# A change to a kernel

A Trainium2 kernel in raw Bass. Each change is traced through the code before it is run; then its result is given, and at the end why.

## The inputs

The reference program's inputs, by name, type and shape:

~~~text
x: float32 [12500, 32]
src: int32 [412500]
dst: int32 [412500]
edge_type_86: int32 [412500]
L0_gnn_attn_w: float32 [64]
L1_gnn_weight: float32 [16, 32, 32]
L1_gnn_w_comp: float32 [86, 16]
L1_gnn_self_loop_weight: float32 [32, 32]
L1_gnn_A1_w: float32 [32, 32]
L1_gnn_A1_b: float32 [32]
L1_gnn_A2_w: float32 [32, 32]
L1_gnn_A2_b: float32 [32]
L1_gnn_rel_emb: float32 [86, 32]
~~~

## The kernel

This version passes the check below. Parts that the changes do not touch are left out, as marked.

~~~python
from contextlib import ExitStack
import concourse.bass as bass
from concourse import mybir
fp32 = mybir.dt.float32
bf16 = mybir.dt.bfloat16
u32 = mybir.dt.uint32
ALU = mybir.AluOpType
ACT = mybir.ActivationFunctionType
AX = mybir.AxisListType
P = 128
N, D, E = 12500, 32, 412500
RELS, BASES = 86, 16
J = 98
NP = P * J
K = 62
GROUPS = 52
T = K * GROUPS
EP = P * T
EB = 512
NEB = EP // EB
SB = 14
SH = SB // 2
PAIRS = GROUPS // 2
F0 = D + 2
W0 = D + 3
RP = RELS // 2
HD = D // 2
W1 = D + 1 + HD
CN = 2 * D + RELS
JC = 2 * GROUPS
CHUNKS = 7
TB = 3
JQ = J // CHUNKS
WC = RELS * D + CN
PB = 512 // D
BIG = 1.0e38
FAR = 4.0e6
SLOPE = 0.01
EPS = 1e-5
assert E <= EP and T * (P - 1) < E and N <= NP and EP % EB == 0 and J % SB == 0
class Order:
    def __init__(self, engine, sem):
        self.engine, self.sem, self.base, self.count, self.per = engine, sem, 0, 0, None
    def done(self, ins):
        ins.then_inc(self.sem, 1)
        self.count += 1
        self.engine.wait_ge(self.sem, self.base + self.count)
    def enter(self, iteration, per):
        self.start, self.per = self.count, per
        self.base, self.count = self.start + iteration * per, 0
    def leave(self, iterations):
        assert self.count == self.per, (self.count, self.per)
        self.base, self.count = 0, self.start + iterations * self.per
def build(nc, x, src, dst, etype, attn_w, weight, w_comp, self_w, a1_w, a1_b, a2_w, a2_b, rel_emb, out):
    def dram(name, shape, dt=fp32):
        return nc.dram_tensor(name, shape, dt, kind="Internal").ap()
# ... lines 57 to 71 left out
    with ExitStack() as ctx:
        def sb(name, shape, dt=fp32):
            return ctx.enter_context(nc.sbuf_tensor(name, shape, dt))
        def sem(name):
            return ctx.enter_context(nc.semaphore(name))
        cont = sb("same_dst_as_before", [P, T])
        sdst_e = sb("dst_score_of_edge", [P, JC * D])
        curr = sdst_e[:, :].rearrange("p (j c) -> p j c", c=D)
# ... lines 80 to 95 left out
        wself = sb("self_loop_weights", [D, D])
        wattn = sb("attention_weights", [P, 2 * D])
        ident = sb("identity", [P, P])
# ... lines 99 to 111 left out
        idx = sb("edge_row_index", [P, 2, K], u32)
# ... lines 113 to 116 left out
        prev, cnt, full, thr, cbase, cedge, y0init, mnew, mcar, e1, e2, cneg = (one[:, i:i + 1] for i in range(12))
        ylast = sb("last_y_hat", [P, D])
        odd = sb("even_odd", [P, 2, 2 * K])
# ... lines 120 to 123 left out
        AW = 25800
        arena = sb("arena", [P, AW])
        def view(at, shape, dt=None):
            n = 1
            for s in shape:
# ... lines 129 to 139 left out
        place_at = [0]
        def take(shape, dt=None):
            v = view(place_at[0], shape, dt)
            n = 1
            for size in shape:
                n *= size
            place_at[0] += n
            return v
        srci, eti, dsti, dstf = (view(i * T, [T], dt) for i, dt in enumerate((u32, u32, u32, None)))
        samples = view(4 * T, [NEB])
        junk = sdst_e[:, 0:T]
        blocks = view(4 * T + NEB, [SB, EB])
        par = view(4 * T + NEB, [T, 2])
        rowi = eti
        z0 = view(0, [T])
        place_at[0] = 0
        g0 = view(4 * T + NEB + SB * EB, [2, K, F0])
        r0 = take([2, K, W0])
        b0 = take([K, D + 1])
        e0 = take([K])
        el0 = take([K])
        neg0 = take([K])
        tm0 = take([K])
        m0 = take([2, K + 1])
        d0 = take([2 * K])
        x0 = take([2 * K])
        ct = take([3 * P])
        cy = take([P])
        cn = take([P])
        cd = take([2 * P])
        cf = take([P])
        tb = view(0, [TB, RP * 2, W1])
        place_at[0] = TB * RELS * W1
        hsp = take([J + 1, P], bf16)
        hT = take([TB, P], bf16)
        xs = take([TB, D])
        xc = zeros[:, 0:JQ * D].rearrange("p (j c) -> p j c", c=D)
        sq = zeros[:, JQ * D:2 * JQ * D].rearrange("p (j c) -> p j c", c=D)
        place_at[0] = 0
        g1 = take([2, K, 2 * W1])
        z1 = take([2, K, D])
        m1 = take([K, 2, D])
        r1 = take([2, K, D])
        lg = take([K])
        th = take([K])
        av = take([K])
        aw = take([K, 2])
        pr = h[:, :, :].rearrange("p j c -> p (j c)")[:, 0:K * 2 * (HD + 1)].rearrange(
            "p (k a c) -> p k a c", a=2, c=HD + 1)
        ms = agg[:, :, :].rearrange("p j c -> p (j c)")[:, 0:K * D].rearrange("p (k c) -> p k c", c=D)
        cs = take([2, D])
        cT = take([2, P])
        ct1 = take([2 * P])
        cn1 = take([P])
        ps = ctx.enter_context(nc.psum_tensor("ps", [P, 8, 512], fp32))
        s_in = sem("s_in")
        s_x = sem("s_x")
        s_w = sem("s_w")
        s_pool_init = sem("s_pool_init")
        s_set = sem("s_set")
        s_v = sem("s_v")
        s_dstf = sem("s_dstf")
        s_dst_d = sem("s_dst_d")
        s_prev = sem("s_prev")
        s_last_d = sem("s_last_d")
# ... lines 205 to 222 left out
        s_zero1_d = sem("s_zero1_d")
        s_z0_d = sem("s_z0_d")
        s_z0 = sem("s_z0")
        s_y0init = sem("s_y0init")
        s_idx0 = [sem(f"s_idx0_{i}") for i in range(2)]
        s_g0 = [sem(f"s_g0_{i}") for i in range(2)]
        s_g0_free = sem("s_g0_free")
        s_d0 = sem("s_d0")
        s_x0 = sem("s_x0")
        s_r0 = sem("s_r0")
        s_r0_d = [sem(f"s_r0_d{i}") for i in range(2)]
        s_r0_free = sem("s_r0_free")
        s_cin = sem("s_cin")
        s_ct = sem("s_ct")
        s_cd = sem("s_cd")
        s_cx = sem("s_cx")
        s_cback = sem("s_cback")
        s_cb = sem("s_cb")
        s_crow = sem("s_crow")
# ... lines 242 to 263 left out
        s_yhat_d = sem("s_yhat_d")
        s_z1_d = sem("s_z1_d")
        s_yinit = sem("s_yinit")
        s_idx1 = [sem(f"s_idx1_{i}") for i in range(2)]
        s_g1 = [sem(f"s_g1_{i}") for i in range(2)]
        s_g1_free = sem("s_g1_free")
        s_z1 = [sem(f"s_z1_{i}") for i in range(2)]
        s_odd = [sem(f"s_odd{i}") for i in range(2)]
        s_lg = sem("s_lg")
        s_th = sem("s_th")
        s_r1 = sem("s_r1")
        s_r1_d = [sem(f"s_r1_d{i}") for i in range(2)]
        s_r1_free = sem("s_r1_free")
        s_cs = sem("s_cs")
        s_ctp = sem("s_ctp")
        s_cT = sem("s_cT")
        s_cmm = sem("s_cmm")
        s_curr = sem("s_curr")
        s_agg1 = [sem(f"s_agg1_{i}") for i in range(J // JQ)]
        s_out = sem("s_out")
        s_out_d = sem("s_out_d")
        SEG = -(-J // CHUNKS // TB) * TB
        SEGS = [SEG] * (CHUNKS - 1) + [J - SEG * (CHUNKS - 1)]
# ... lines 287 to 290 left out
        def edges(ap, lo, hi):
            return ap[lo * T:hi * T].rearrange("(p t) -> p t", t=T)
        def nodes(ap, lo, hi):
            return ap[lo * J:hi * J, :].rearrange("(p j) c -> p j c", j=J)
        def spread(ap, shape):
            return ap.unsqueeze(len(ap.shape)).to_broadcast(shape)
        block = ctx.enter_context(nc.Block())
        @block.sync
        def _(sp):
# ... lines 300 to 315 left out
            for b in range(2):
                sp.dma_start(idx[:, b, :], src_c[:, b * K:(b + 1) * K]).then_inc(s_idx0[b], 16)
            sp.wait_ge(s_feat0, 1)
            sp.dma_start(feat0_d.rearrange("(p j) c -> p j c", j=J), agg[:, :, 0:F0]).then_inc(s_feat0_d, 16)
# ... lines 320 to 325 left out
            sp.dma_start(prev[1:P, :], dst_chunks[0:P - 1, T - 1:T],
                         allow_slow_non_contiguous=True).then_inc(s_prev, 16)
            sp.dma_start(last_d.rearrange("(k c) -> k c", c=1),
                         dst_d.rearrange("(k e) c -> k (e c)", e=EB)[:, EB - 1:EB],
                         allow_slow_non_contiguous=True).then_inc(s_last_d, 16)
            sp.wait_ge(s_last_d, 16)
            sp.dma_start(samples, last_d.partition_broadcast(P)).then_inc(s_samples, 16)
# ... lines 333 to 339 left out
            sp.dma_start(a1b[:, D:D + 1], a1_b.rearrange("(a b) -> a b", b=1)).then_inc(s_w, 16)
            sp.dma_start(wself[:, :], self_w).then_inc(s_w, 16)
            for i, (w, bias) in enumerate(((a1_w, a1_b), (a2_w, a2_b))):
                at = RELS * D + i * D
# ... lines 344 to 364 left out
            sp.wait_ge(s_end_d, 32)
            sp.dma_start(start[:, :], end_d[0:NP].rearrange("(p j) -> p j", j=J)).then_inc(s_start, 16)
            row_c = row_d.rearrange("(p t) c -> p (t c)", t=T)
            sp.wait_ge(s_z0_d, 16 * J)
            sp.dma_start(z0, z0_d.rearrange("(p t) c -> p (t c)", t=T)).then_inc(s_z0, 16)
            z1_h = z1_d.rearrange("(p k t) c -> p k (t c)", p=P, t=K // 2)
            r0_c = r0_d.rearrange("(p t) c -> p t c", t=T)
            def store0(b, g, turn):
                sp.wait_ge(s_r0, g + 1)
                sp.dma_start(r0_c[:, bass.ds(g * K, K), :], r0[:, b, :, :]).then_inc(s_r0_d[b], 16)
                sp.wait_ge(s_r0_d[b], 16 * turn)
                sp.sem_inc(s_r0_free, 1)
                sp.dma_start(z1_h[:, bass.ds(g * 2, 2), :], zeros[:, :].unsqueeze(1).to_broadcast([P, 2, K * D // 2])) \
                    .then_inc(s_zero1_d, 16)
            with sp.Fori(0, PAIRS - 1) as it:
                for b in range(2):
                    store0(b, 2 * it + b, it + 1)
                    sp.dma_start(idx[:, b, :], src_c[:, bass.ds((2 * it + b + 2) * K, K)]).then_inc(s_idx0[b], 16)
            for b in range(2):
                store0(b, GROUPS - 2 + b, PAIRS)
            for b in range(2):
                sp.wait_ge(s_g0[b], 16 * K * PAIRS)
                sp.dma_start(idx[:, b, :], row_c[:, b * K:(b + 1) * K]).then_inc(s_idx1[b], 16)
            t_j = table_d.rearrange("(p j r) c -> p j (r c)", j=J, r=RP)
            def store_table(b, n):
                sp.wait_ge(s_ev_act, 6 * n + 12)
                sp.wait_ge(s_ev_dve, 4 * n + 8)
                sp.dma_start(t_j[:, bass.ds(n, 1), :].rearrange("p a c -> p (a c)"),
                             tb[:, b, :, :].rearrange("p r c -> p (r c)")).then_inc(s_tb[b], 16)
            store_table(0, 0)
# ... lines 395 to 408 left out
            def load1(b, at):
                sp.dma_start(z1[:, b, :, :], z1_c[:, bass.ds(at, K), :]).then_inc(s_z1[b], 16)
            def load_odd(b, at):
                sp.dma_start(odd[:, b, :], odd_c[:, bass.ds(at * 2, 2 * K)]).then_inc(s_odd[b], 16)
            def store1(b, g, turn):
                sp.wait_ge(s_r1, g + 1)
                sp.dma_start(r1_c[:, bass.ds(g * K, K), :], r1[:, b, :, :]).then_inc(s_r1_d[b], 16)
                sp.wait_ge(s_r1_d[b], 16 * turn)
                sp.sem_inc(s_r1_free, 1)
            for b in range(2):
                load1(b, b * K)
                load_odd(b, b * K)
            with sp.Fori(0, PAIRS - 1) as it:
                for b in range(2):
                    sp.wait_ge(s_g1[b], 16 * K * (it + 1))
                    sp.dma_start(idx[:, b, :], row_c[:, bass.ds((2 * it + b + 2) * K, K)]).then_inc(s_idx1[b], 16)
                    sp.wait_ge(s_lg, 2 * it + b + 1)
                    load1(b, (2 * it + b + 2) * K)
                    store1(b, 2 * it + b, it + 1)
                    load_odd(b, (2 * it + b + 2) * K)
            for b in range(2):
                store1(b, GROUPS - 2 + b, PAIRS)
            stores = 0
            for q in range(J // JQ):
                sp.wait_ge(s_out, q + 1)
                at = slice(q * JQ, (q + 1) * JQ)
# ... lines 435 to 443 left out
            sp.wait_ge(s_out_d, stores * 16)
            sp.wait_ge(s_zero1_d, 16 * GROUPS)
            sp.wait_ge(s_feat0_d, 16)
            sp.wait_ge(s_sdst_d, 16)
# ... lines 448 to 451 left out
        def _(pool):
            def gather(tile, table, index, done):
                pool.indirect_dma_start(tile, None, table, bass.IndirectOffsetOnAxis(ap=index, axis=0)) \
                    .then_inc(done, 16)
            pool.iota(nid_u[:, :], [[1, J]], base=0, channel_multiplier=J).then_inc(s_pool_init, 1)
            pool.iota(cbase_u[:, :], [[0, 1]], base=0, channel_multiplier=T).then_inc(s_pool_init, 1)
            pool.memset(ident[:, :], 0.0).then_inc(s_pool_init, 1)
            pool.wait_ge(s_pool_init, 3)
            pool.affine_select(out=ident[:, :], in_=ident[:, :], compare_op=ALU.not_equal, fill=1.0,
# ... lines 461 to 482 left out
            with pool.Fori(1, PAIRS) as it:
                for b in range(2):
# ... lines 485 to 487 left out
                    for k in range(K):
                        gather(g0[:, b, k, :], feat0_d, idx[:, b, k:k + 1], s_g0[b])
            def fix(rows, width, all_stored, turn):
                pool.wait_ge(all_stored, GROUPS + 2)
                gather(crow[:, 0:width], rows, cedge_u[:, 0:1], s_crow)
                pool.wait_ge(s_cfix, turn)
                pool.indirect_dma_start(rows, bass.IndirectOffsetOnAxis(ap=cedge_u[:, 0:1], axis=0),
                                        cfix[:, 0:width], None).then_inc(s_cfix_d, 16)
                pool.wait_ge(s_cfix_d, 16 * turn)
            fix(r0_d, W0, s_r0_free, 1)
            for j in range(J):
                gather(agg[:, j, :], r0_d, last[:, j:j + 1], s_agg0[j // JQ])
            pool.wait_ge(s_zero1_d, 16 * GROUPS)
            for j in range(J):
                if j == SEG * (CHUNKS - 2):
# ... lines 503 to 523 left out
        def _(act):
            act.wait_ge(s_sqrt_in, 1)
            act.activation(curr[:, 0:J, :], agg[:, :, 0:D], ACT.Square).then_inc(s_sq, 1)
            act.wait_ge(s_sqrt_in, 2)
            act.activation(rstd[:, :], small[:, :], ACT.Sqrt).then_inc(s_sqrt, 1)
            act.wait_ge(s_pool_init, 4)
            act.activation(identb[:, :], ident[:, :], ACT.Copy).then_inc(s_identb, 1)
            act.wait_ge(s_wps, 1)
            per = 5
            for q in range(0, D, per):
                n = min(per, D - q)
                act.activation(wall[0:D, 0:RELS * D].rearrange("i (r o) -> i o r", o=D)[:, q:q + n, :],
                               ps[0:D, q // per, 0:n * RELS].rearrange("i (o r) -> i o r", r=RELS),
                               ACT.Copy).then_inc(s_wrel, 1)
            act.activation(wall[:, RELS * D + 2 * D:WC], ps[0:D + 1, 7, 0:RELS], ACT.Copy).then_inc(s_wrel, 1)
            with act.Fori(0, GROUPS) as g:
                act.wait_ge(s_d0, g + 1)
                act.activation(x0, d0, ACT.Exp).then_inc(s_x0, 1)
            act.wait_ge(s_cd, 1)
            act.activation(cd[0:D + 1, :], cd[0:D + 1, :], ACT.Exp).then_inc(s_cx, 1)
            act.wait_ge(s_ce, 1)
            act.activation(one[:, 9:11], one[:, 9:11], ACT.Exp).then_inc(s_cex, 1)
            def root(c):
                at = slice(c * JQ, (c + 1) * JQ)
                act.wait_ge(s_sqrt_in, 3 + c)
                act.activation(rstd[:, at], small[:, at], ACT.Sqrt).then_inc(s_sqrt, 1)
            root(0)
            root(1)
            act.sem_inc(s_ev_act, 6)
            def take_transposed(b):
                act.activation(hT[:, b, :], ps[:, 7, 0:2 * P], ACT.Copy).then_inc(s_hT, 1)
            act.wait_ge(s_tp, 1)
            take_transposed(0)
            def slot(n, b):
                act.wait_ge(s_tp, n + 2)
                act.wait_ge(s_pnode, n + 1)
                take_transposed((b + 1) % TB)
                act.wait_ge(s_tb_free, n + 1)
                for q in (0, 2, 4):
                    act.wait_ge(s_pbank, 6 * n + q + 1)
                    act.activation(tb[:, b, q * PB:(q + 1) * PB, 0:D],
                                   ps[:, q, :].rearrange("p (r c) -> p r c", c=D),
                                   ACT.Copy).then_inc(s_ev_act, 1)
                act.wait_ge(s_pnode, n + 2)
                act.activation(xs[:, b, :], ps[:, 6, 0:D], ACT.Copy).then_inc(s_ev_act, 1)
                act.activation(tb[:, b, :, D], ps[:, 6, 2 * D:CN], ACT.Copy).then_inc(s_ev_act, 1)
                act.activation(yhat[:, bass.ds(n, 1), :].rearrange("p a c -> p (a c)"), ps[:, 6, D:2 * D],
                               ACT.Copy).then_inc(s_ev_act, 1)
            for c in range(CHUNKS):
                if 1 <= c < CHUNKS - 1:
                    root(c + 1)
                if c == CHUNKS - 2:
                    act.wait_ge(s_h1, CHUNKS)
                    act.dma_start(h1_d.rearrange("(p j) c -> p j c", j=J), h[:, :, :]).then_inc(s_h1_d, 16)
                with act.Fori(0, SEGS[c] // TB) as it:
                    for u in range(TB):
                        slot(SEG * c + TB * it + u, u)
                for u in range(SEGS[c] % TB):
                    slot(SEG * c + SEGS[c] // TB * TB + u, u)
            act.wait_ge(s_hl, 16 * J)
            with act.Fori(0, GROUPS) as g:
                act.wait_ge(s_lg, g + 1)
                act.activation(th, lg, ACT.Tanh, scale=float(D) ** -0.5).then_inc(s_th, 1)
                for i in range(2):
                    act.activation(cs[:, i, :], curr[:, bass.ds(2 * g + i, 1), :].rearrange("p a c -> p (a c)"),
                                   ACT.Copy).then_inc(s_cs, 1)
                act.wait_ge(s_ctp, g + 1)
                act.activation(cT[0:D, :, :].rearrange("c i p -> c (i p)"), ps[0:D, 4, 0:2 * P],
                               ACT.Copy).then_inc(s_cT, 1)
                act.wait_ge(s_cmm, g + 1)
                act.nop(nofuse=True)
                act.activation(curr[:, bass.ds(2 * g, 2), :].rearrange("p a c -> p (a c)"), ps[:, 5, 0:2 * D],
                               ACT.Copy).then_inc(s_curr, 1)
        @block.tensor
        def _(pe):
            pe.wait_ge(s_w, 160)
            bas = basis.rearrange("b (i o) -> b i o", o=D)
            for q in range(D):
                nc.tensor.matmul(ps[0:D, q // 5, q % 5 * RELS:(q % 5 + 1) * RELS], bas[:, :, q], comp_t[:, :],
                                 start=True, stop=True)
            nc.tensor.matmul(ps[0:D + 1, 7, 0:RELS], a1b[:, :], rel_t[:, :], start=True, stop=True) \
                .then_inc(s_wps, 1)
            pe.wait_ge(s_pool_init, 4)
            pe.wait_ge(s_wrel, 8)
            pe.wait_ge(s_cin, 1)
            for i in range(3):
                ins = nc.tensor.transpose(ps[0:D + 1, 0, i * P:(i + 1) * P], cin[:, i, :], ident[:, :])
            ins.then_inc(s_ct, 1)
            pe.wait_ge(s_cback, 1)
            nc.tensor.transpose(ps[:, 1, 0:D + 1], cn[0:D + 1, :], ident[0:D + 1, 0:D + 1])
            nc.tensor.transpose(ps[:, 1, D + 1:2 * D + 2], cy[0:D + 1, :], ident[0:D + 1, 0:D + 1]) \
                .then_inc(s_cb, 1)
            pe.wait_ge(s_h1, 1)
            pe.wait_ge(s_identb, 1)
            pe.wait_ge(s_wplaced, 9 * 16)
            def transpose_slot(n):
                parts = hsp[:, bass.ds(n, 1), :].rearrange("p a c -> p (a c)")
                for i in range(2):
                    ins = nc.tensor.matmul(ps[:, 7, i * P:(i + 1) * P], parts[:, i * P:(i + 1) * P], identb[:, :],
                                           start=True, stop=True)
                ins.then_inc(s_tp, 1)
            transpose_slot(0)
            pe.nop(nofuse=True).then_inc(s_pnode, 1)
            def slot(n, b):
                pe.wait_ge(s_hT, n + 1)
                pe.nop(nofuse=True)
                transpose_slot(n + 1)
                for q in range(6):
                    if q % 2 == 0:
                        pe.wait_ge(s_ev_act, 6 * n + q // 2 + 1)
                    else:
                        pe.wait_ge(s_ev_dve, 4 * n + q // 2 + 1)
                    cols = min(PB, RELS - q * PB) * D
                    at = slice(q * 512, q * 512 + cols)
                    nc.tensor.matmul(ps[:, q, 0:cols], hT[:, b, 0:P], wa[:, at], start=True, stop=False)
                    nc.tensor.matmul(ps[:, q, 0:cols], hT[:, b, P:2 * P], wb[:, at], start=False, stop=True) \
                        .then_inc(s_pbank, 1)
                pe.wait_ge(s_ev_act, 6 * n + 6)
                at = slice(RELS * D, WC)
                nc.tensor.matmul(ps[:, 6, 0:CN], hT[:, b, 0:P], wa[:, at], start=True, stop=False)
                nc.tensor.matmul(ps[:, 6, 0:CN], hT[:, b, P:2 * P], wb[:, at], start=False, stop=False)
                nc.tensor.matmul(ps[:, 6, 0:CN], ones3[:, :], wbias[:, :], start=False, stop=True) \
                    .then_inc(s_pnode, 1)
            for c in range(CHUNKS):
                pe.wait_ge(s_h1, min(c + 2, CHUNKS))
                with pe.Fori(0, SEGS[c] // TB) as it:
                    for u in range(TB):
                        slot(SEG * c + TB * it + u, u)
                for u in range(SEGS[c] % TB):
                    slot(SEG * c + SEGS[c] // TB * TB + u, u)
            with pe.Fori(0, GROUPS) as g:
                pe.wait_ge(s_cs, 2 * g + 2)
                for i in range(2):
                    ins = nc.tensor.transpose(ps[0:D, 4, i * P:(i + 1) * P], cs[:, i, :], ident[:, :])
                ins.then_inc(s_ctp, 1)
                pe.wait_ge(s_cT, g + 1)
                for i in range(2):
                    ins = nc.tensor.matmul(ps[:, 5, i * D:(i + 1) * D], cT[0:D, i, :], wself[:, :],
                                           start=True, stop=True)
                ins.then_inc(s_cmm, 1)
            pe.wait_ge(s_cin, 2)
            for i in range(2):
                ins = nc.tensor.transpose(ps[0:D, 0, i * P:(i + 1) * P], cin[:, i, 0:D], ident[:, :])
            ins.then_inc(s_ct, 1)
            pe.wait_ge(s_cback, 2)
            nc.tensor.transpose(ps[:, 1, 0:D], cn1[0:D, :], ident[0:D, 0:D]).then_inc(s_cb, 1)
        @block.vector
        def _(v):
            order = Order(v, s_v)
            done = order.done
            pad = e_rest
            v.memset(xt[:, :, :], 0.0)
# ... lines 676 to 686 left out
            roots = [0]
            def layer_norm(at, count, xc, sq, to, square=None):
                sm, wide = small[:, at], [P, count, D]
                done(v.tensor_reduce(sm, xt[:, at, :], AX.X, ALU.add))
# ... lines 691 to 694 left out
                else:
                    v.tensor_tensor(xc, xt[:, at, :], spread(sm, wide), ALU.add).then_inc(s_sqrt_in, 1)
                    v.wait_ge(square, 1)
                done(v.tensor_reduce(sm, sq, AX.X, ALU.add))
# ... lines 699 to 707 left out
            def weighted(half):
                w = wattn[:, half * D:(half + 1) * D].unsqueeze(1).to_broadcast([P, J, D])
                done(v.tensor_tensor(sq0, h0, w, ALU.mult))
# ... lines 711 to 749 left out
            for q in range(J // SH):
                v.wait_ge(s_blk[q % 2], 16 * SH * (q // 2 + 1))
                for i in range(SH):
                    j = q * SH + i
                    ins = v.tensor_scalar(junk[:, 0:EB], blocks[:, j % SB, :], nid[:, j:j + 1], None, ALU.is_le,
                                          ALU.add, accum_out=ccnt[:, j:j + 1])
                    if i < SH - 1:
                        done(ins)
                ins.then_inc(s_blk_used, 1)
                v.wait_ge(s_blk_used, q + 1)
            v.scalar_tensor_tensor(out=end[:, :], in0=kcnt[:, :], scalar=float(EB), in1=ccnt[:, :], op0=ALU.mult,
                                   op1=ALU.add).then_inc(s_end, 1)
            v.wait_ge(s_start, 16)
            done(v.tensor_tensor(nonempty[:, :], start[:, :], end[:, :], ALU.is_lt))
            done(v.tensor_scalar(kcnt[:, :], nonempty[:, :], -FAR, FAR, ALU.mult, ALU.add))
            v.tensor_tensor(scat[:, :], start[:, :], kcnt[:, :], ALU.add)
            v.tensor_scalar(last[:, :], end[:, :], -1.0, 0.0, ALU.add, ALU.max).then_inc(s_nodeidx, 1)
            v.wait_ge(s_z0, 16)
            v.wait_ge(s_y0init, 16)
            v.wait_ge(s_nodeidx, 1)
            done(v.tensor_tensor_scan(sdst_e[:, 0:T], cont[:, :], z0, y0init, ALU.mult, ALU.add))
            v.memset(m0[:, 1, K:K + 1], -BIG).then_inc(s_g0_free, 2)
            v.memset(r0[:, 1, K - 1:K, :], 0.0).then_inc(s_r0_free, 2)
            v.wait_ge(s_r0_free, 2)
            with v.Fori(0, PAIRS) as it:
                order.enter(it, 10)
                for b in range(2):
                    g = 2 * it + b
                    at = bass.ds(g * K, K)
                    v.wait_ge(s_g0[b], 16 * K * (it + 1))
                    v.tensor_scalar(neg0, cont[:, at], BIG, -BIG, ALU.mult, ALU.add)
                    done(v.tensor_tensor(e0, g0[:, b, :, D + 1], sdst_e[:, at], ALU.add))
                    done(v.scalar_tensor_tensor(out=el0, in0=e0, scalar=SLOPE, in1=e0, op0=ALU.mult, op1=ALU.max))
                    v.tensor_copy(m0[:, b, 0:1], m0[:, 1 - b, K:K + 1])
                    done(v.tensor_tensor_scan(m0[:, b, 1:K + 1], neg0, el0, m0[:, 1 - b, K:K + 1], ALU.add, ALU.max))
                    v.tensor_tensor(d0[:, K:2 * K], el0, m0[:, b, 1:K + 1], ALU.subtract)
                    done(v.tensor_tensor(tm0, m0[:, b, 0:K], neg0, ALU.add))
                    v.tensor_tensor(d0[:, 0:K], tm0, m0[:, b, 1:K + 1], ALU.subtract).then_inc(s_d0, 1)
                    v.wait_ge(s_x0, g + 1)
                    v.tensor_tensor(b0, g0[:, b, :, 0:D + 1], spread(x0[:, K:2 * K], [P, K, D + 1]), ALU.mult) \
                        .then_inc(s_g0_free, 1)
                    v.wait_ge(s_g0_free, g + 3)
                    v.wait_ge(s_r0_free, g + 1)
                    v.tensor_copy(r0[:, b, :, D + 2], idx[:, b, :])
                    done(v.tensor_copy(r0[:, b, :, D + 1], m0[:, b, 1:K + 1]))
                    for c in range(D + 1):
                        ins = v.tensor_tensor_scan(r0[:, b, :, c], x0[:, 0:K], b0[:, :, c],
                                                   r0[:, 1 - b, K - 1, c:c + 1], ALU.mult, ALU.add)
                    ins.then_inc(s_r0, 1)
                    v.wait_ge(s_r0, g + 1)
                order.leave(PAIRS)
            F, C = D + 1, P - 1
            tail = r0[:, 1, K - 1, :]
            v.tensor_copy(cin[:, 0, :], tail[:, 0:F])
            v.tensor_copy(cin[:, 1, :], tail[:, F:F + 1].to_broadcast([P, F]))
            v.tensor_scalar(cin[:, 2, :], thr.to_broadcast([P, F]), BIG, -BIG, ALU.mult, ALU.add).then_inc(s_cin, 1)
            v.tensor_scalar(cneg, cont[:, 0:1], BIG, -BIG, ALU.mult, ALU.add)
            v.memset(cd[0:F, :], 0.0)
            v.memset(cy[0:F, 0:1], -BIG)
            v.memset(cn[0:F, 0:1], 0.0)
            v.wait_ge(s_ct, 1)
            done(v.tensor_copy(ct[0:F, :], ps[0:F, 0, 0:3 * P]))
            sums, maxs, negs = (ct[0:F, i * P:i * P + C] for i in range(3))
            done(v.tensor_tensor_scan(cy[0:F, 1:P], negs, maxs, -BIG, ALU.add, ALU.max))
            done(v.tensor_tensor(cf[0:F, 0:C], cy[0:F, 0:C], negs, ALU.add))
            v.tensor_tensor(cd[0:F, 0:C], cf[0:F, 0:C], cy[0:F, 1:P], ALU.subtract)
# ... lines 816 to 834 left out
            v.memset(hsp[:, J, :], 0.0)
            v.wait_ge(s_zero1_d, 16 * GROUPS)
            def finish(q):
                at, wide = slice(q * JQ, (q + 1) * JQ), [P, JQ, D]
# ... lines 839 to 846 left out
                def place(first, count, part):
                    return v.tensor_copy(blocks8[:, :, first:first + count, :],
                                         part.unsqueeze(2).to_broadcast([P, JQ, count, D]))
# ... lines 850 to 859 left out
            def slot(n, b):
                v.wait_ge(s_tb_free, n + 1)
                for q in (1, 3, 5):
                    rels = min(PB, RELS - q * PB)
                    v.wait_ge(s_pbank, 6 * n + q + 1)
                    v.tensor_copy(tb[:, b, q * PB:q * PB + rels, 0:D],
                                  ps[:, q, 0:rels * D].rearrange("p (r c) -> p r c", c=D)).then_inc(s_ev_dve, 1)
                v.wait_ge(s_ev_act, 6 * n + 10)
                v.tensor_copy(tb[:, b, :, D + 1:W1].rearrange("p (r a) c -> p r a c", a=2),
                              xs[:, b, :].rearrange("p (a c) -> p a c", a=2).unsqueeze(1)
                              .to_broadcast([P, RP, 2, HD])).then_inc(s_ev_dve, 1)
            for c in range(CHUNKS):
                if 1 <= c < CHUNKS - 1:
                    finish(c + 1)
                with v.Fori(0, SEGS[c] // TB) as it:
                    for u in range(TB):
                        slot(SEG * c + TB * it + u, u)
                for u in range(SEGS[c] % TB):
                    slot(SEG * c + SEGS[c] // TB * TB + u, u)
            v.wait_ge(s_yinit, 16)
            v.memset(av, 0.0).then_inc(s_g1_free, 2)
            v.memset(r1[:, 1, K - 1:K, :], 0.0).then_inc(s_r1_free, 2)
            v.wait_ge(s_r1_free, 2)
            v.wait_ge(s_g1_free, 2)
            with v.Fori(0, PAIRS) as it:
                order.enter(it, 10)
                for b in range(2):
                    g = 2 * it + b
                    at = bass.ds(g * K, K)
                    v.wait_ge(s_z1[b], 16 * (it + 1))
                    for c in range(D):
                        ins = v.tensor_tensor_scan(z1[:, b, :, c], cont[:, at], z1[:, b, :, c], ylast[:, c:c + 1],
                                                   ALU.mult, ALU.add)
                    done(ins)
                    v.tensor_copy(ylast[:, :], z1[:, b, K - 1, :])
                    v.wait_ge(s_g1[b], 16 * K * (it + 1))
                    v.wait_ge(s_odd[b], 16 * (it + 1))
                    rows = g1[:, b, :, :].rearrange("p k (a c) -> p k a c", a=2)
                    which = odd[:, b, :].rearrange("p (k a) -> p k a", a=2)
                    v.tensor_tensor(pr[:, :, :, HD], rows[:, :, :, D], which, ALU.mult)
                    done(v.tensor_tensor(pr[:, :, :, 0:HD], rows[:, :, :, D + 1:W1],
                                         z1[:, b, :, :].rearrange("p k (a c) -> p k a c", a=2), ALU.mult))
                    v.tensor_reduce(lg, pr.rearrange("p k a c -> p k (a c)"), AX.X, ALU.add).then_inc(s_lg, 1)
                    v.wait_ge(s_th, g + 1)
                    done(v.tensor_scalar(av, th, 0.0, None, ALU.max))
                    done(v.tensor_tensor(aw, which, spread(av, [P, K, 2]), ALU.mult))
                    v.tensor_tensor(m1, rows[:, :, :, 0:D], spread(aw, [P, K, 2, D]), ALU.mult) \
                        .then_inc(s_g1_free, 1)
                    v.wait_ge(s_g1_free, g + 3)
                    done(v.tensor_tensor(ms, m1[:, :, 0, :], m1[:, :, 1, :], ALU.add))
                    v.wait_ge(s_r1_free, g + 1)
                    for c in range(D):
                        ins = v.tensor_tensor_scan(r1[:, b, :, c], cont[:, at], ms[:, :, c],
                                                   r1[:, 1 - b, K - 1, c:c + 1], ALU.mult, ALU.add)
                    ins.then_inc(s_r1, 1)
                    v.wait_ge(s_r1, g + 1)
                order.leave(PAIRS)
            v.tensor_copy(cin[:, 0, 0:D], r1[:, 1, K - 1, :])
            v.tensor_copy(cin[:, 1, 0:D], thr.to_broadcast([P, D])).then_inc(s_cin, 1)
            v.memset(cn1[0:D, 0:1], 0.0)
            v.wait_ge(s_ct, 2)
            done(v.tensor_copy(ct1[0:D, :], ps[0:D, 0, 0:2 * P]))
            v.tensor_tensor_scan(cn1[0:D, 1:P], ct1[0:D, P:P + C], ct1[0:D, 0:C], 0.0, ALU.mult, ALU.add) \
                .then_inc(s_cback, 1)
            v.wait_ge(s_cb, 2)
            done(v.tensor_copy(cnb[:, 0, 0:D], ps[:, 1, 0:D]))
            v.wait_ge(s_crow, 32)
            v.scalar_tensor_tensor(out=cfix[:, 0:D], in0=cnb[:, 0, 0:D], scalar=cont[:, 0:1], in1=crow[:, 0:D],
                                   op0=ALU.mult, op1=ALU.add).then_inc(s_cfix, 1)
            v.wait_ge(s_curr, GROUPS)
            for q in range(J // JQ):
                at = slice(q * JQ, (q + 1) * JQ)
# ... lines 932 to 934 left out
                v.scalar_tensor_tensor(out=xt[:, at, :], in0=yhat[:, at, :], scalar=0.0, in1=xt[:, at, :],
                                       op0=ALU.max, op1=ALU.add).then_inc(s_out, 1)
INPUTS = ["x", "src", "dst", "edge_type_86", "L0_gnn_attn_w", "L1_gnn_weight", "L1_gnn_w_comp",
          "L1_gnn_self_loop_weight", "L1_gnn_A1_w", "L1_gnn_A1_b", "L1_gnn_A2_w", "L1_gnn_A2_b", "L1_gnn_rel_emb"]
def kernel(**inputs):
# ... lines 940 to 944 left out
    for name in INPUTS:
        a = np.ascontiguousarray(inputs[name])
        arrays[f"in_{name}"] = a
        args.append(nc.dram_tensor(f"in_{name}", a.shape, mybir.dt.from_np(a.dtype), kind="ExternalInput").ap())
    args.append(nc.dram_tensor("out_0", (N, D), fp32, kind="ExternalOutput").ap())
# ... lines 950 to 953 left out
~~~

## The check

Each version is built for the chip and then run in the instruction-level simulator with its race detector on. The run must end, and the outputs must be finite and agree with the reference within bounds. A version can fail by a data race, a semaphore race, a deadlock, NaN or inf, wrong values, a read of memory that it has not written, or a refusal by the build. The simulator fills memory that was never written with NaN and refuses most reads of bytes that still belong to an earlier tile.

## Change 1, to the kernel above

~~~diff
--- before.py
+++ after.py
@@ -160,9 +160,7 @@
         el0 = take([K])
         neg0 = take([K])
         tm0 = take([K])
-        m0 = take([2, K + 1])
         d0 = take([2 * K])
-        x0 = take([2 * K])
         ct = take([3 * P])
         cy = take([P])
         cn = take([P])
@@ -178,12 +176,10 @@
         place_at[0] = 0
         g1 = take([2, K, 2 * W1])
         z1 = take([2, K, D])
-        m1 = take([K, 2, D])
+        m1e = take([K, D])
         r1 = take([2, K, D])
         lg = take([K])
-        th = take([K])
         av = take([K])
-        aw = take([K, 2])
         pr = h[:, :, :].rearrange("p j c -> p (j c)")[:, 0:K * 2 * (HD + 1)].rearrange(
             "p (k a c) -> p k a c", a=2, c=HD + 1)
         ms = agg[:, :, :].rearrange("p j c -> p (j c)")[:, 0:K * D].rearrange("p (k c) -> p k c", c=D)
@@ -192,6 +188,16 @@
         ct1 = take([2 * P])
         cn1 = take([P])
         ps = ctx.enter_context(nc.psum_tensor("ps", [P, 8, 512], fp32))
+        sdp = [ps[:, 0, i * K:(i + 1) * K] for i in range(2)]
+        x0 = ps[:, 0, 2 * K:4 * K]
+        neg0p, slope0 = (ps[:, 0, i * K:(i + 1) * K] for i in range(4, 6))
+        m0 = ps[:, 0, 6 * K:8 * K + 2].rearrange("p (a k) -> p a k", a=2)
+        z1p = ps[:, 0:4, :].rearrange("p b (k c) -> p (b k) c", c=D)[:, 0:K, :]
+        m1o = z1p
+        contp = [ps[:, 4, i * K:(i + 1) * K] for i in range(2)]
+        oddp = [ps[:, 4, (2 + 2 * i) * K:(4 + 2 * i) * K] for i in range(2)]
+        aw = ps[:, 4, 6 * K:8 * K].rearrange("p (k a) -> p k a", a=2)
+        th = ps[:, 5, 256:256 + K]
         s_in = sem("s_in")
         s_x = sem("s_x")
         s_w = sem("s_w")
@@ -229,6 +235,9 @@
         s_g0_free = sem("s_g0_free")
         s_d0 = sem("s_d0")
         s_x0 = sem("s_x0")
+        s_sde = sem("s_sde")
+        s_sdp = sem("s_sdp")
+        s_rx = sem("s_rx")
         s_r0 = sem("s_r0")
         s_r0_d = [sem(f"s_r0_d{i}") for i in range(2)]
         s_r0_free = sem("s_r0_free")
@@ -270,6 +279,8 @@
         s_z1 = [sem(f"s_z1_{i}") for i in range(2)]
         s_odd = [sem(f"s_odd{i}") for i in range(2)]
         s_lg = sem("s_lg")
+        s_contp = sem("s_contp")
+        s_z1_used = sem("s_z1_used")
         s_th = sem("s_th")
         s_r1 = sem("s_r1")
         s_r1_d = [sem(f"s_r1_d{i}") for i in range(2)]
@@ -371,6 +382,7 @@
             r0_c = r0_d.rearrange("(p t) c -> p t c", t=T)
             def store0(b, g, turn):
                 sp.wait_ge(s_r0, g + 1)
+                sp.wait_ge(s_rx, g + 3)
                 sp.dma_start(r0_c[:, bass.ds(g * K, K), :], r0[:, b, :, :]).then_inc(s_r0_d[b], 16)
                 sp.wait_ge(s_r0_d[b], 16 * turn)
                 sp.sem_inc(s_r0_free, 1)
@@ -422,7 +434,7 @@
                 for b in range(2):
                     sp.wait_ge(s_g1[b], 16 * K * (it + 1))
                     sp.dma_start(idx[:, b, :], row_c[:, bass.ds((2 * it + b + 2) * K, K)]).then_inc(s_idx1[b], 16)
-                    sp.wait_ge(s_lg, 2 * it + b + 1)
+                    sp.wait_ge(s_z1_used, 2 * it + b + 1)
                     load1(b, (2 * it + b + 2) * K)
                     store1(b, 2 * it + b, it + 1)
                     load_odd(b, (2 * it + b + 2) * K)
@@ -536,9 +548,22 @@
                                ps[0:D, q // per, 0:n * RELS].rearrange("i (o r) -> i o r", r=RELS),
                                ACT.Copy).then_inc(s_wrel, 1)
             act.activation(wall[:, RELS * D + 2 * D:WC], ps[0:D + 1, 7, 0:RELS], ACT.Copy).then_inc(s_wrel, 1)
-            with act.Fori(0, GROUPS) as g:
+            act.sem_inc(s_rx, 2)
+            act.wait_ge(s_sde, 1)
+            act.activation(sdp[0], sdst_e[:, 0:K], ACT.Copy).then_inc(s_sdp, 1)
+            def soft0(g, b, more):
                 act.wait_ge(s_d0, g + 1)
                 act.activation(x0, d0, ACT.Exp).then_inc(s_x0, 1)
+                if more:
+                    act.activation(sdp[1 - b], sdst_e[:, bass.ds((g + 1) * K, K)], ACT.Copy).then_inc(s_sdp, 1)
+                act.wait_ge(s_r0_free, g + 1)
+                act.activation(r0[:, b, :, D + 2], idx[:, b, :], ACT.Copy)
+                act.activation(r0[:, b, :, D + 1], m0[:, b, 1:K + 1], ACT.Copy).then_inc(s_rx, 1)
+            with act.Fori(0, PAIRS - 1) as it:
+                for b in range(2):
+                    soft0(2 * it + b, b, True)
+            soft0(GROUPS - 2, 0, True)
+            soft0(GROUPS - 1, 1, False)
             act.wait_ge(s_cd, 1)
             act.activation(cd[0:D + 1, :], cd[0:D + 1, :], ACT.Exp).then_inc(s_cx, 1)
             act.wait_ge(s_ce, 1)
@@ -581,19 +606,31 @@
                 for u in range(SEGS[c] % TB):
                     slot(SEG * c + SEGS[c] // TB * TB + u, u)
             act.wait_ge(s_hl, 16 * J)
-            with act.Fori(0, GROUPS) as g:
+            def masks(b, g, turn):
+                act.wait_ge(s_odd[b], 16 * turn)
+                act.activation(contp[b], cont[:, bass.ds(g * K, K)], ACT.Copy)
+                act.activation(oddp[b], odd[:, b, :], ACT.Copy).then_inc(s_contp, 1)
+            def edges1(g, b, turn):
                 act.wait_ge(s_lg, g + 1)
                 act.activation(th, lg, ACT.Tanh, scale=float(D) ** -0.5).then_inc(s_th, 1)
+                if turn is not None:
+                    masks(1 - b, g + 1, turn)
                 for i in range(2):
                     act.activation(cs[:, i, :], curr[:, bass.ds(2 * g + i, 1), :].rearrange("p a c -> p (a c)"),
                                    ACT.Copy).then_inc(s_cs, 1)
                 act.wait_ge(s_ctp, g + 1)
-                act.activation(cT[0:D, :, :].rearrange("c i p -> c (i p)"), ps[0:D, 4, 0:2 * P],
+                act.activation(cT[0:D, :, :].rearrange("c i p -> c (i p)"), ps[0:D, 5, 0:2 * P],
                                ACT.Copy).then_inc(s_cT, 1)
                 act.wait_ge(s_cmm, g + 1)
                 act.nop(nofuse=True)
-                act.activation(curr[:, bass.ds(2 * g, 2), :].rearrange("p a c -> p (a c)"), ps[:, 5, 0:2 * D],
+                act.activation(curr[:, bass.ds(2 * g, 2), :].rearrange("p a c -> p (a c)"), ps[:, 6, 0:2 * D],
                                ACT.Copy).then_inc(s_curr, 1)
+            masks(0, 0, 1)
+            with act.Fori(0, PAIRS - 1) as it:
+                edges1(2 * it, 0, it + 1)
+                edges1(2 * it + 1, 1, it + 2)
+            edges1(GROUPS - 2, 0, PAIRS)
+            edges1(GROUPS - 1, 1, None)
         @block.tensor
         def _(pe):
             pe.wait_ge(s_w, 160)
@@ -654,11 +691,11 @@
             with pe.Fori(0, GROUPS) as g:
                 pe.wait_ge(s_cs, 2 * g + 2)
                 for i in range(2):
-                    ins = nc.tensor.transpose(ps[0:D, 4, i * P:(i + 1) * P], cs[:, i, :], ident[:, :])
+                    ins = nc.tensor.transpose(ps[0:D, 5, i * P:(i + 1) * P], cs[:, i, :], ident[:, :])
                 ins.then_inc(s_ctp, 1)
                 pe.wait_ge(s_cT, g + 1)
                 for i in range(2):
-                    ins = nc.tensor.matmul(ps[:, 5, i * D:(i + 1) * D], cT[0:D, i, :], wself[:, :],
+                    ins = nc.tensor.matmul(ps[:, 6, i * D:(i + 1) * D], cT[0:D, i, :], wself[:, :],
                                            start=True, stop=True)
                 ins.then_inc(s_cmm, 1)
             pe.wait_ge(s_cin, 2)
@@ -767,21 +804,26 @@
             v.wait_ge(s_z0, 16)
             v.wait_ge(s_y0init, 16)
             v.wait_ge(s_nodeidx, 1)
-            done(v.tensor_tensor_scan(sdst_e[:, 0:T], cont[:, :], z0, y0init, ALU.mult, ALU.add))
+            v.tensor_tensor_scan(sdst_e[:, 0:T], cont[:, :], z0, y0init, ALU.mult, ALU.add).then_inc(s_sde, 1)
+            v.wait_ge(s_sde, 1)
             v.memset(m0[:, 1, K:K + 1], -BIG).then_inc(s_g0_free, 2)
             v.memset(r0[:, 1, K - 1:K, :], 0.0).then_inc(s_r0_free, 2)
             v.wait_ge(s_r0_free, 2)
             with v.Fori(0, PAIRS) as it:
-                order.enter(it, 10)
+                order.enter(it, 12)
                 for b in range(2):
                     g = 2 * it + b
                     at = bass.ds(g * K, K)
+                    done(v.tensor_scalar(neg0p, cont[:, at], BIG, -BIG, ALU.mult, ALU.add))
+                    v.tensor_copy(neg0, neg0p)
+                    v.wait_ge(s_sdp, g + 1)
                     v.wait_ge(s_g0[b], 16 * K * (it + 1))
-                    v.tensor_scalar(neg0, cont[:, at], BIG, -BIG, ALU.mult, ALU.add)
-                    done(v.tensor_tensor(e0, g0[:, b, :, D + 1], sdst_e[:, at], ALU.add))
-                    done(v.scalar_tensor_tensor(out=el0, in0=e0, scalar=SLOPE, in1=e0, op0=ALU.mult, op1=ALU.max))
+                    done(v.tensor_tensor(e0, g0[:, b, :, D + 1], sdp[b], ALU.add))
+                    done(v.tensor_scalar(slope0, e0, SLOPE, None, ALU.mult))
+                    done(v.tensor_tensor(el0, slope0, e0, ALU.max))
+                    v.wait_ge(s_rx, g + 1)
                     v.tensor_copy(m0[:, b, 0:1], m0[:, 1 - b, K:K + 1])
-                    done(v.tensor_tensor_scan(m0[:, b, 1:K + 1], neg0, el0, m0[:, 1 - b, K:K + 1], ALU.add, ALU.max))
+                    done(v.tensor_tensor_scan(m0[:, b, 1:K + 1], neg0p, el0, m0[:, 1 - b, K:K + 1], ALU.add, ALU.max))
                     v.tensor_tensor(d0[:, K:2 * K], el0, m0[:, b, 1:K + 1], ALU.subtract)
                     done(v.tensor_tensor(tm0, m0[:, b, 0:K], neg0, ALU.add))
                     v.tensor_tensor(d0[:, 0:K], tm0, m0[:, b, 1:K + 1], ALU.subtract).then_inc(s_d0, 1)
@@ -790,8 +832,6 @@
                         .then_inc(s_g0_free, 1)
                     v.wait_ge(s_g0_free, g + 3)
                     v.wait_ge(s_r0_free, g + 1)
-                    v.tensor_copy(r0[:, b, :, D + 2], idx[:, b, :])
-                    done(v.tensor_copy(r0[:, b, :, D + 1], m0[:, b, 1:K + 1]))
                     for c in range(D + 1):
                         ins = v.tensor_tensor_scan(r0[:, b, :, c], x0[:, 0:K], b0[:, :, c],
                                                    r0[:, 1 - b, K - 1, c:c + 1], ALU.mult, ALU.add)
@@ -882,34 +922,35 @@
             v.wait_ge(s_r1_free, 2)
             v.wait_ge(s_g1_free, 2)
             with v.Fori(0, PAIRS) as it:
-                order.enter(it, 10)
+                order.enter(it, 8)
                 for b in range(2):
                     g = 2 * it + b
-                    at = bass.ds(g * K, K)
+                    v.wait_ge(s_contp, g + 1)
                     v.wait_ge(s_z1[b], 16 * (it + 1))
                     for c in range(D):
-                        ins = v.tensor_tensor_scan(z1[:, b, :, c], cont[:, at], z1[:, b, :, c], ylast[:, c:c + 1],
+                        ins = v.tensor_tensor_scan(z1p[:, :, c], contp[b], z1[:, b, :, c], ylast[:, c:c + 1],
                                                    ALU.mult, ALU.add)
-                    done(ins)
-                    v.tensor_copy(ylast[:, :], z1[:, b, K - 1, :])
+                    ins.then_inc(s_z1_used, 1)
+                    v.wait_ge(s_z1_used, g + 1)
+                    v.tensor_copy(ylast[:, :], z1p[:, K - 1, :])
                     v.wait_ge(s_g1[b], 16 * K * (it + 1))
-                    v.wait_ge(s_odd[b], 16 * (it + 1))
                     rows = g1[:, b, :, :].rearrange("p k (a c) -> p k a c", a=2)
-                    which = odd[:, b, :].rearrange("p (k a) -> p k a", a=2)
+                    which = oddp[b].rearrange("p (k a) -> p k a", a=2)
                     v.tensor_tensor(pr[:, :, :, HD], rows[:, :, :, D], which, ALU.mult)
                     done(v.tensor_tensor(pr[:, :, :, 0:HD], rows[:, :, :, D + 1:W1],
-                                         z1[:, b, :, :].rearrange("p k (a c) -> p k a c", a=2), ALU.mult))
+                                         z1p.rearrange("p k (a c) -> p k a c", a=2), ALU.mult))
                     v.tensor_reduce(lg, pr.rearrange("p k a c -> p k (a c)"), AX.X, ALU.add).then_inc(s_lg, 1)
                     v.wait_ge(s_th, g + 1)
                     done(v.tensor_scalar(av, th, 0.0, None, ALU.max))
                     done(v.tensor_tensor(aw, which, spread(av, [P, K, 2]), ALU.mult))
-                    v.tensor_tensor(m1, rows[:, :, :, 0:D], spread(aw, [P, K, 2, D]), ALU.mult) \
+                    v.tensor_tensor(m1o, rows[:, :, 1, 0:D], spread(aw[:, :, 1], [P, K, D]), ALU.mult)
+                    v.tensor_tensor(m1e, rows[:, :, 0, 0:D], spread(aw[:, :, 0], [P, K, D]), ALU.mult) \
                         .then_inc(s_g1_free, 1)
                     v.wait_ge(s_g1_free, g + 3)
-                    done(v.tensor_tensor(ms, m1[:, :, 0, :], m1[:, :, 1, :], ALU.add))
+                    done(v.tensor_tensor(ms, m1e, m1o, ALU.add))
                     v.wait_ge(s_r1_free, g + 1)
                     for c in range(D):
-                        ins = v.tensor_tensor_scan(r1[:, b, :, c], cont[:, at], ms[:, :, c],
+                        ins = v.tensor_tensor_scan(r1[:, b, :, c], contp[b], ms[:, :, c],
                                                    r1[:, 1 - b, K - 1, c:c + 1], ALU.mult, ALU.add)
                     ins.then_inc(s_r1, 1)
                     v.wait_ge(s_r1, g + 1)
~~~

### Trace

1. The diff in order.
   - Arena: `m0`, `x0`, `th`, `aw` leave SBUF, and `m1` becomes `m1e`.
   - New PSUM views. Bank 0: `sdp`, `x0`, `neg0p`, `slope0`, `m0`. Banks 0-3: `z1p`/`m1o`. Bank 4: `contp`, `oddp`, `aw`. Bank 5: `th` at columns 256-317.
   - New semaphores: `s_sde`, `s_sdp`, `s_rx`, `s_contp`, `s_z1_used`.
   - sync: `store0` also waits `s_rx`, and the `z1` reload waits `s_z1_used`.
   - scalar: `soft0` takes over columns D+1 and D+2 of `r0` and copies `sdst_e` into `sdp`. `masks` copies `cont` and `odd` to bank 4. Transposes move to bank 5 and the self-loop product to bank 6.
   - tensor: the same bank moves.
   - vector: the edge loops read the PSUM views, and `order.enter` takes 12 and 8.

2. Shapes. `m0` ends at 8*62+2 = 498 of 512 columns. `z1p` takes 62*32 = 1984 of 2048 columns. Bank 4 ends at 496. `th` ends at 318, above the transposes' 0:256. All are fp32, accessed by ScalarE, VectorE or TensorE, which may reach PSUM; no DMA or GpSimd instruction touches them. Everything fits, and the arena only shrinks.

3. Counts of `done`. Layer-0 body: `neg0p`, `e0`, `slope0`, `el0`, the scan and `tm0` make 6, twice is 12. Layer-1 body: `pr`, `av`, `aw`, `ms` make 4, twice is 8. Both match `enter`, so `leave` holds.

4. Could layer 0 deadlock? g=0: `s_sde` reaches 1, scalar writes `sdp[0]`, `s_sdp`=1, and vector passes `s_sdp >= 1`. `s_rx` starts at 2, so `s_rx >= g+1` passes for g=0 and 1. At g=2 vector needs 3, which scalar gives after g=0, needing only `s_d0 >= 1` and `s_r0_free >= 1`. `store0` for g=0 needs `s_rx >= 3`, the same increment. At g=51 vector needs `s_sdp >= 52`: one initial plus 51 with `more` true gives 52. No cycle.

5. Is `m0[b]` overwritten while scalar still copies it? Vector at g=2 waits `s_rx >= 3`, posted by scalar's g=0 copy out of `m0[:, 0, 1:K+1]`. At g=30 it waits 31 = 2 + 29 copies, groups 0 to 28. That covers the slot's last reader, and the same wait stands before the write of `m0[:, b, 0:1]`. Closed.

6. Is `idx[b]` reloaded under scalar's read? The reload follows `store0`, whose `sp.wait_ge(s_rx, g + 3)` covers scalar's reads for g. Scalar's writes into `r0[b]` wait `s_r0_free >= g+1`, meaning 2 + (g-1), so the store of g-2 has finished. Closed in the loop.

7. Who reads the moved columns of `r0` other than the store? After the loop:
   `tail = r0[:, 1, K - 1, :]`, then `v.tensor_copy(cin[:, 1, :], tail[:, F:F + 1].to_broadcast([P, F]))` with F = D+1.
   That element is column D+1 of slot 1, last row. It used to be written by VectorE under `done`. Now scalar writes it in `soft0(GROUPS - 1, 1, False)`, whose completion posts `s_rx` = 2 + 52 = 54.

8. Which wait before the copy covers `s_rx >= 54`? Vector's last `s_rx` wait is at g=51, for 52, which proves scalar groups 0 to 49. `s_x0 >= 52` is posted before the column copies. `s_r0_free >= 52` means 50 stores, groups 0 to 49, and therefore `s_rx >= 52` again. `s_r0 >= 52` is VectorE's own increment. Between the loop and `cin` only `order.leave`, `F, C` and `tail` stand. Nothing orders ScalarE's write of `r0[:, 1, :, D + 1]` for g=51 before VectorE's read. The 33 scans usually make the read late, but that is duration, not an ordering edge. This is a true read-after-write race, present on every schedule as an unordered pair.

9. Are bank 0 accesses kept apart? In `soft0`, after `s_x0` is incremented, scalar writes `sdp[1 - b]` with no further wait. Vector, released by `s_x0 >= g+1`, reads `x0` in bank 0 for `b0`. Scalar also reads `m0` there while vector's scans read `x0`. The Trainium skill's PSUM page says two different engines on the same bank and quadrant at one time collide even at disjoint columns, reads against reads included. The pair is unordered in each of 52 groups.

10. Is bank 0 free at loop entry? The weight setup has TensorE write `ps[0:D, 0, 0:430]` and scalar read it for `s_wrel`. The first `neg0p` write, columns 248-309, precedes `v.wait_ge(s_sdp, g + 1)`. Before it `s_sde` is vector's own increment. Earlier vector lines are partly left out, so an ordering through them is undecided; no printed one is seen.

11. Layer 1, banks 4 and 5. `masks(1 - b, g + 1, turn)` writes bank 4 just after `s_th`, while vector reads `which` and writes `aw` in bank 4. `th` is read by vector after `s_th`, while TensorE, released by `s_cs >= 2g+2`, transposes into bank 5. No edge separates either pair, so the same bank rule is broken. Byte-wise, `contp[1-b]` was last read by the g-1 scans, finished before `s_lg` for g, so those bytes are safe.

12. Other layer-1 moves. `z1p` becomes `m1o` only after `done` on `pr` and after the `ylast` copy, which precedes that `done`. The next `z1p` scans follow `done` on `ms`. The `z1` reload waits `s_z1_used >= g+1`, after the last scan that reads `z1[b]`. `load_odd` follows `store1`, which waits `s_r1 >= g+1`; vector reached that after `s_contp >= g+1`, so the `odd` copy was done. `s_odd` turns run 1 to 26 for both slots. `th` is rewritten only after `s_lg >= g+2`, after `av`. These close.

13. Weighing: no count stalls, and the values would probably be right under ordinary timing. The missing order on `r0[:, 1, K-1, D+1]` before `cin` is definite, and the shared banks 0, 4 and 5 are a second ground of the same class, met earlier in the run. The forecast is a data race.

Verdict before the run: it fails with a data race (chance of passing: 6 in 100).

### Result

The version failed with a data race.

~~~text
PsumBankConflict: PSUM bank conflict (core 0): DVE WRITE(ps) and the earlier Activation WRITE(ps) both use PSUM bank 0, partitions 0-31, and nothing orders them: the earlier instruction is Activation instruction #12 and engine DVE is only synchronized with Activation instructions through #11.
Prior Instruction I-3512 : ACT Activation wait:S[s_sde]>=1 out=[dt.float32@ps_set:[[4096, 128], [1, 62]]] in=[dt.float32@dst_score_of_edge_set:[[3328, 128], [1, 62]], 0, 1, 0] func=ActivationFunctionType.Copy  update:S[s_sdp]++1
Current Instruction I-6411 : DVE Memset out=[dt.float32@ps_set+497:[[4096, 128], [1, 1]]] mode=Const constant=4271273625  update:S[s_g0_free]+=2
~~~

## Trying a fix

The message pairs ScalarE's `sdp[0]` copy (its #12, released by `s_sde`) with VectorE's memset at `ps+497`, which is 6*62 + 63 + 62, `m0[:, 1, K:K + 1]`. Both follow `s_sde`; VectorE is synchronized only through #11, and its `s_sdp` wait comes later. Packing `sdp` and `m0` into bank 0 set it off, before the loop pairs of step 9. A repair must order every cross-engine bank pair: `sdp` alone in bank 1, `m0` in bank 2 with `s_rx >= g + 2`, so that ScalarE's previous `m0` read has ended. Step 11 needs one bank per mask slot, and `th` with `aw` away from TensorE. Step 8 needs `s_rx >= GROUPS + 2` before `cin`. Separate banks keep the PSUM operands and ScalarE's copies.

~~~diff
--- before.py
+++ after.py
@@ -189,14 +189,14 @@
         cn1 = take([P])
         ps = ctx.enter_context(nc.psum_tensor("ps", [P, 8, 512], fp32))
-        sdp = [ps[:, 0, i * K:(i + 1) * K] for i in range(2)]
+        sdp = [ps[:, 1, i * K:(i + 1) * K] for i in range(2)]
         x0 = ps[:, 0, 2 * K:4 * K]
         neg0p, slope0 = (ps[:, 0, i * K:(i + 1) * K] for i in range(4, 6))
-        m0 = ps[:, 0, 6 * K:8 * K + 2].rearrange("p (a k) -> p a k", a=2)
+        m0 = ps[:, 2, 6 * K:8 * K + 2].rearrange("p (a k) -> p a k", a=2)
         z1p = ps[:, 0:4, :].rearrange("p b (k c) -> p (b k) c", c=D)[:, 0:K, :]
         m1o = z1p
-        contp = [ps[:, 4, i * K:(i + 1) * K] for i in range(2)]
-        oddp = [ps[:, 4, (2 + 2 * i) * K:(4 + 2 * i) * K] for i in range(2)]
-        aw = ps[:, 4, 6 * K:8 * K].rearrange("p (k a) -> p k a", a=2)
-        th = ps[:, 5, 256:256 + K]
+        contp = [ps[:, 4 + 3 * i, 0:K] for i in range(2)]
+        oddp = [ps[:, 4 + 3 * i, 2 * K:4 * K] for i in range(2)]
+        aw = ps[:, 6, 0:2 * K].rearrange("p (k a) -> p k a", a=2)
+        th = ps[:, 6, 256:256 + K]
         s_in = sem("s_in")
         s_x = sem("s_x")
@@ -624,5 +624,5 @@
                 act.wait_ge(s_cmm, g + 1)
                 act.nop(nofuse=True)
-                act.activation(curr[:, bass.ds(2 * g, 2), :].rearrange("p a c -> p (a c)"), ps[:, 6, 0:2 * D],
+                act.activation(curr[:, bass.ds(2 * g, 2), :].rearrange("p a c -> p (a c)"), ps[:, 5, 2 * P:2 * P + 2 * D],
                                ACT.Copy).then_inc(s_curr, 1)
             masks(0, 0, 1)
@@ -696,5 +696,5 @@
                 pe.wait_ge(s_cT, g + 1)
                 for i in range(2):
-                    ins = nc.tensor.matmul(ps[:, 6, i * D:(i + 1) * D], cT[0:D, i, :], wself[:, :],
+                    ins = nc.tensor.matmul(ps[:, 5, 2 * P + i * D:2 * P + (i + 1) * D], cT[0:D, i, :], wself[:, :],
                                            start=True, stop=True)
                 ins.then_inc(s_cmm, 1)
@@ -822,5 +822,5 @@
                     done(v.tensor_scalar(slope0, e0, SLOPE, None, ALU.mult))
                     done(v.tensor_tensor(el0, slope0, e0, ALU.max))
-                    v.wait_ge(s_rx, g + 1)
+                    v.wait_ge(s_rx, g + 2)
                     v.tensor_copy(m0[:, b, 0:1], m0[:, 1 - b, K:K + 1])
                     done(v.tensor_tensor_scan(m0[:, b, 1:K + 1], neg0p, el0, m0[:, 1 - b, K:K + 1], ALU.add, ALU.max))
@@ -841,4 +841,5 @@
             F, C = D + 1, P - 1
             tail = r0[:, 1, K - 1, :]
+            v.wait_ge(s_rx, GROUPS + 2)
             v.tensor_copy(cin[:, 0, :], tail[:, 0:F])
             v.tensor_copy(cin[:, 1, :], tail[:, F:F + 1].to_broadcast([P, F]))
~~~

In layer 0, `s_d0`/`s_x0` order bank 0, `s_d0`/`s_sdp` bank 1, and `s_d0` with the stronger `s_rx` wait bank 2. In layer 1, mask banks 4 and 7 alternate, `s_lg`/`s_th` order bank 6, and TensorE and ScalarE alternate in bank 5, which ends at column 320. The new waits are reachable: `s_rx` starts at 2 and reaches 54. A conflict in left-out lines or a numerical difference could still show, but the printed order makes passing likely. Chance of passing: 82 in 100.

The patched version passed the check.

The run confirms that the edits together pass; none was tested alone, so the `s_rx` wait before `tail` is not proven by it, nor was the patched version run on a chip. It cures the unordered bank sharing and keeps the operands in PSUM. What it gives up: with `s_rx >= g + 2`, VectorE's scan into `m0` no longer overlaps ScalarE's column copies of the group before.

## Why change 1 failed

The Trainium skill's PSUM page gives the deciding rule: two engines may not use one bank and quadrant at once, even in disjoint columns. Before the change `m0` was an SBUF tile and no ScalarE copy of `sdst_e` into `sdp` existed, so nothing here could meet. A chip would be harmed whenever the two writes overlap: that page gives `PSUM_COLLISION` and mostly dropped writes.

The trace in hindsight. The forecast was right, but its headline cause was another one. Step 9 came nearest, applying the bank rule to bank 0; it named loop pairs and missed the earlier memset.

Step 9's "in each of 52 groups" holds for ScalarE's `m0` reads against `x0`; the `sdp[1 - b]` write occurs in 51. Step 10 rested on left-out lines. The message's "through #11" likely settles its doubt, #11 being the last weight copy by count. Step 5's "Closed" holds for bytes only: `s_rx >= g + 1` leaves ScalarE's read of the other `m0` slot, in the same bank, unordered with the scan. Step 13's "met earlier in the run" holds for bank 0 only: banks 4 and 5 are shared in layer 1, after the `cin` read.

The `r0` tail race of steps 7 and 8 is sound by the code, though not reported. The patched version's `v.wait_ge(s_rx, GROUPS + 2)` asks for 54, the start value 2 plus all 52 groups, and so closes it. For step 11, the patched version gives each mask slot its own bank, 4 or 7, and moves `aw` and `th` to bank 6.

To carry over. When small buffers move from SBUF into shared PSUM banks, list every access of each engine by bank, initialising memsets before the loop included, and require an order, by a wait or a chain of waits, between any two accesses of different engines to one bank and 32-partition quadrant, even where the columns are disjoint.
